# A change to a kernel

A Trainium2 kernel in raw Bass. Each change is traced through the code before it is run; then its result is given, and at the end why.

## The inputs

From the reference program:

~~~python
kernel_name = 'mk_adaln_d2_jaxref_r8_28c836'
~~~

The reference program's inputs, by name, type and shape:

~~~text
L0_attn_x: float32 [8, 256, 128]
L0_attn_w_qkv: float32 [384, 128]
L0_attn_w_gated: float32 [128, 128]
L0_attn_w_proj: float32 [128, 128]
L0_attn_gn_weight: float32 [128]
L0_attn_gn_bias: float32 [128]
L0_ffn_Wg: float32 [128, 8]
L0_ffn_W1: float32 [8, 128, 512]
L0_ffn_b1: float32 [8, 512]
L0_ffn_W2: float32 [8, 512, 128]
L0_ffn_b2: float32 [8, 128]
L0_c: float32 [8, 128]
L0_wmod: float32 [128, 768]
L1_attn_Wq: float32 [128, 128]
L1_attn_Wk: float32 [128, 128]
L1_attn_Wv: float32 [128, 128]
L1_attn_Wo: float32 [128, 128]
L1_ffn_router_w: float32 [8, 128]
L1_ffn_router_b: float32 [8]
L1_ffn_gate_w: float32 [8, 512, 128]
L1_ffn_up_w: float32 [8, 512, 128]
L1_ffn_down_w: float32 [8, 128, 512]
L1_c: float32 [8, 128]
L1_wmod: float32 [128, 768]
~~~

## The kernel

This version passes the check below. Parts that the changes do not touch are left out, as marked.

~~~python
from contextlib import ExitStack
import numpy as np
import concourse.bass as bass
from concourse import mybir
F32 = mybir.dt.float32
BF16 = mybir.dt.bfloat16
I32 = mybir.dt.int32
U32 = mybir.dt.uint32
ALU = mybir.AluOpType
ACT = mybir.ActivationFunctionType
AX_X = mybir.AxisListType.X
P = 128
NB, T, C = 8, 256, 128
H, HD = 16, 8
E, F = 8, 512
TOK = NB * T
NT = TOK // P
KT = T // P
FK = F // P
CHOICES = 2
TILES = (CHOICES * TOK + E * (P - 1)) // P
RING = 4
PEEL = TILES % RING + RING
TURNS = (TILES - PEEL) // RING - 1
# ... lines 25 to 29 left out
STACKS = 4
TWO_ONES = float(np.array([0x3F803F80], np.uint32).view(np.float32)[0])
CONST_COLS = [("ident", P), ("causal", P), ("same_head", P),
              ("head_avg", P), ("before", P), ("iota", P), ("expert_id", P), ("restart", P),
              ("steps128", 16), ("trash", TILES), ("tile_id", 32), ("pid1", 1)]
# ... lines 35 to 39 left out
D_MAJOR = np.arange(C).reshape(H, HD).T.reshape(-1)
def shape_constants():
# ... lines 42 to 59 left out
    put("ident", np.eye(P))
    put("causal", p[:, None] <= p[None, :])
    put("same_head", h[:, None] == h[None, :])
    put("head_avg", (h[:, None] == h[None, :]) / HD)
    put("before", p[:, None] < p[None, :])
    put("iota", p[None, :])
    put("expert_id", (p // NT)[None, :])
    put("restart", (p % NT != 0)[None, :])
    put("steps128", (P * np.arange(16))[None, :])
    put("trash", CHOICES * TOK + 1 + P * np.arange(TILES)[None, :] + p[:, None])
    put("tile_id", np.arange(2 * NT)[None, :])
    put("pid1", (p + 1)[:, None])
    return out.astype(np.float32), rotary.astype(np.float32)
LAYER0_TOTAL = {
    **dict.fromkeys(("x_t_ps", "h_t", "v_ps", "x_mid", "out_ps", "w_out", "o_t", "h_mul",
# ... lines 75 to 81 stand in the diff
    "pv_": 4 * NB, "slot_ps": CHOICES * NT, "hot_lane": CHOICES * NT, "hot_vals": 2, "gb_bc": 16,
    **{f"mod_bc{r}": 16 * NB // 4 for r in range(4)},
    "h_stored": 16 * NB // 2, "parts_out": 16 * NB // 2, "stacked": 96 * NB // 2, "pair_in": 32 * NB // 2,
    "y_out": 64 * NB // 2, "y_in": 16 * NB // 2,
}
def exists(n):
    return not isinstance(n, int) or 0 <= n < TILES
def all_tiles(eng, step):
    for n in range(PEEL):
        step(n, n % RING, n // RING)
    with eng.Fori(0, TURNS) as i:
        for u in range(PEEL, PEEL + RING):
            step(i * RING + u, u % RING, i + u // RING)
    for n in range(TILES - RING, TILES):
        step(n, n % RING, n // RING)
def split_layer(name):
    for at in (-1, -3):
        for base in (name[:at], name[:at - 1]):
            if base in LAYER0_TOTAL and name[at] in "01":
                return base, int(name[at]), name[at:][1:]
    return name, 0, ""
class Named(dict):
# ... lines 104 to 109 left out
def at_least(eng, sem, count, base=0):
    if not isinstance(count, int) or count > 0:
        eng.wait_ge(sem, count + base)
def cnt(b):
    return max(0, min(b + 1, NB))
def adaln_layers(nc, ins, out):
    ctx = ExitStack()
    with ctx:
        def sb(name, shape, dt=F32):
            return ctx.enter_context(nc.sbuf_tensor(name, [P] + shape, dt))
# ... lines 120 to 122 left out
        sem = Named(lambda name: handle["%s%s" % split_layer(name)[::2]])
        base = Named(lambda name: LAYER0_TOTAL[split_layer(name)[0]] * split_layer(name)[1]
                     if split_layer(name)[0] in LAYER0_TOTAL else 0)
        X = sb("X", [NT, C])
# ... lines 127 to 129 left out
        mod_pad = sb("mod_pad", [P])
        mod_t = mod_pad[:, 0:2 * 6 * NB].rearrange("p (l k b) -> p l k b", l=2, k=6)
        mod_rows = sb("mod_rows", [C])
        ones = sb("ones", [P])
        ones_b = sb("ones_b", [P], BF16)
        before_b = sb("before_b", [P], BF16)
        iota_b = sb("iota_b", [P], BF16)
        ident_b = sb("ident_b", [P], BF16)
        half_neg = sb("half_neg", [2])
        w_qk = sb("w_qk", [2 * C])
        w_v = sb("w_v", [C])
        w_proj = sb("w_proj", [C])
        gn = sb("gn", [2])
        router_w = sb("router_w", [2, E])
        router_b = sb("router_b", [E])
# ... lines 145 to 151 stand in the diff
        var_eps = sb("var_eps", [2, KT])
        rstd = sb("rstd", [2, KT])
        xh = sb("xh", [2, 2, KT, C])
        h_t = sb("h_t", [2, T])
        h_tok = sb("h_tok", [2, KT, C])
        h2_t = sb("h2_t", [T])
        rot = sb("rot", [2, 2 * T])
        qk = sb("qk", [3, 2 * T])
        rest = sb("rest", [2, 2 * T])
        parts = sb("parts", [2, PARTS, 2 * T], BF16)
        stack_q = sb("stack_q", [STACKS, H * T], BF16)
        stack_k = sb("stack_k", [STACKS, H * T], BF16)
        V = sb("V", [5, KT, H * 9 + 24])
        probs = sb("probs", [4, 512])
        y_pad = sb("y_pad", [2, 4 * T])
# ... lines 167 to 175 left out
        mod_bc = sb("mod_bc", [4, 3 * C])
        gb_bc = sb("gb_bc", [NB, C])
        w_out = sb("w_out", [2, C])
# ... lines 179 to 182 left out
        logits = sb("logits", [E, NT])
# ... lines 184 to 190 left out
        picked_b = sb("picked_b", [E, NT], BF16)
        tiles_before_b = sb("tiles_before_b", [E, NT], BF16)
        total_b = sb("total_b", [E], BF16)
        over = sb("over", [E, 16])
        n_tiles = sb("n_tiles", [E])
        tile_end = sb("tile_end", [E])
        tile_start = sb("tile_start", [E])
# ... lines 198 to 203 left out
        tile_exp_f = sb("tile_exp_f", [TILES])
        tile_exp = sb("tile_exp", [TILES], I32)
        ident_lo = sb("ident_lo", [TILES])
        ident_all = sb("ident_all", [TILES])
        empty = sb("empty", [TILES])
        empty_at = sb("empty_at", [TILES])
        wrap = sb("wrap", [TILES])
        src_f = sb("src_f", [TILES])
        src_row = sb("src_row", [TILES], U32)
        dst_row = sb("dst_row", [TILES], U32)
        h_tmp = sb("h_tmp", [KT, C])
        gate_tmp = sb("gate_tmp", [3, 2 * 2, NB])
        neg_mask = sb("neg_mask", [P], BF16)
        def guests(host, host_dt, layout):
            axes = "abcd"[:len(host.shape) - 1]
            flat = host[(slice(None),) * len(host.shape)]
            if len(axes) > 1:
                flat = flat.rearrange(f"p {' '.join(axes)} -> p ({' '.join(axes)})")
            if host_dt == BF16:
                flat = flat.bitcast(F32)
            views, at = [], 0
            for shape, dt in layout:
                words = int(np.prod(shape)) // (2 if dt == BF16 else 1)
                v = flat[:, at:at + words]
                at += words
                v = v.bitcast(dt) if dt != F32 else v
                if len(shape) > 1:
                    names = [f"n{i}" for i in range(len(shape))]
                    v = v.rearrange(f"p ({' '.join(names)}) -> p {' '.join(names)}", **dict(zip(names, shape)))
                views.append(v)
            return views
        (mod_w,) = guests(stack_q[:, STACKS - 1, :], BF16, [([2, 6 * C], F32)])
        sgate, y_state = guests(stack_q[:, STACKS - 1, :], BF16, [([6, T], F32), ([3, P], F32)])
        (w_now,) = guests(stack_q[:, STACKS - 1, :], BF16, [([2, 2, F], F32)])
        hid_t, hid_g = guests(stack_k[:, STACKS - 1, :], BF16, [([2, F], F32)] * 2)
        rotary, w_qks, w_gate, state, k_tok = guests(
# ... lines 240 to 245 stand in the diff
        x_rows, y_rows, x_t, r_eq, r_idx, second, picked, upto = guests(
            probs, F32, [([RING, C], F32), ([RING, C], F32), ([2, P], F32)] + [([E, NT], F32)] * 5)
        B2, pick, place, place_c = guests(y_pad, F32, [([E, C], F32), ([CHOICES, E, NT], F32)] + [([E, NT], F32)] * 2)
        bank = [ctx.enter_context(nc.psum_tensor(f"bank{i}", [P, 512], F32)) for i in range(4)]
        pair = [ctx.enter_context(nc.psum_tensor(f"pair{i}", [P, 1024], F32)) for i in range(2)]
        P0, P1, P2, Y0 = bank
        HIDDEN = P1[:, :], P2[:, :]
        UP = Y0[:, :], pair[0][:, 0:512]
        Y_ROWS = pair[0][:, 512:512 + C], pair[1][:, 0:C]
        parts_d = dram("parts_d", [2, 2, PARTS, 2, HD, H * T], BF16)
        y_d = dram("y_d", [2, 2, HD + 1, H, T])
        den_d = dram("den_d", [2, H, T])
        max_d = dram("max_d", [2, 2 * H, T], BF16)
        mod_d = dram("mod_d", [P, C])
        h_d = [dram(f"h_d{l}", [TOK, C]) for l in range(2)]
        ye_d = [dram(f"ye_d{l}", [CHOICES * TOK + TILES * P, C]) for l in range(2)]
# ... lines 262 to 272 left out
        LAG = {0: dict(scores=2, back=4, route=5, last=6), 1: dict(scores=2, max_rows=3, probs=4, dens=5, back=6, route=7, last=7)}
# ... lines 274 to 279 left out
        def _(sp):
# ... lines 281 to 295 left out
            sp.dma_start(router_b[:, :], ins["router_b"].rearrange("(a e) -> a e", a=1).broadcast_to((P, E)))\
              .then_inc(sem["late_in"], 16)
            def store_h(l, b):
                sp.wait_ge(sem[f"h_tok{l}"], base[f"h_tok{l}"] + 2 * (b + 1))
                sp.dma_start(h_d[l][b * T:(b + 1) * T, :].rearrange("(k p) c -> p k c", p=P), h_tok[:, b % 2])\
                  .then_inc(sem[f"h_stored{l}_{b % 2}"], 16)
            def store_parts(l, b):
                sp.wait_ge(sem[f"part3_{l}"], base[f"part3_{l}"] + b + 1)
                d = parts_d[l, b % 2]
                at_least(sp, sem[f"stacked{l}_{b % 2}"], 96 * (b // 2), base[f"stacked{l}_{b % 2}"])
                sp.dma_start(d.rearrange("a s d (h t) -> (d h) (a s) t", t=T),
                             parts[:, b % 2, :, :].rearrange("p a (s t) -> p (a s) t", s=2))\
                  .then_inc(sem[f"parts_out{l}_{b % 2}"], 16)
            def load_stacks(l, b):
                d = parts_d[l, b % 2]
                sp.wait_ge(sem[f"parts_out{l}_{b % 2}"], base[f"parts_out{l}_{b % 2}"] + 16 * (b // 2 + 1))
                if l == 0 and b < STACKS - 1:
                    sp.wait_ge(sem[f"stack_q_set"], b + 1)
                    sp.wait_ge(sem[f"stack_k_set"], b + 1)
                if l == 1 and b == STACKS - 1:
                    sp.wait_ge(sem["stack_q_set"], STACKS)
                    sp.wait_ge(sem["stack_k_set"], STACKS)
# ... lines 318 to 323 left out
                for k_part, n in ((0, 3), (1, 2), (2, 1)):
                    sp.dma_start(stack_q[row:row + n * HD, r, :], d[0:n, 0]).then_inc(sem[f"stacked{l}_{b % 2}"], 16)
                    k_src = d[k_part:k_part + 1, 1]
                    sp.dma_start(stack_k[row:row + n * HD, r, :], k_src.broadcast_to((n, HD, H * T)) if n > 1 else k_src)\
                      .then_inc(sem[f"stacked{l}_{b % 2}"], 16)
                    row += n * HD
            def unpad_y(l, b):
# ... lines 331 to 336 left out
                for j in range(4):
                    dst = y_d[l, b % 2, 0:rows].rearrange("d (g j) t -> j d g t", j=4)[j]
                    src = y_pad[32 * j:32 * j + rows, b % 2, :]
                    sp.dma_start(dst, src.rearrange("d (g t) -> d g t", g=4)).then_inc(sem[f"y_out{l}_{b % 2}"], 16)
            def load_y(l, b):
                sp.wait_ge(sem[f"y_out{l}_{b % 2}"], base[f"y_out{l}_{b % 2}"] + 64 * (b // 2 + 1))
                at_least(sp, sem[f"o_t{l}"], cnt(b - 3), base[f"o_t{l}"])
                sp.dma_start(y_t[:, b % 3, :], y_d[l, b % 2, 0:HD].rearrange("d h t -> (d h) t"))\
                  .then_inc(sem[f"y_in{l}_{b % 2}"], 16)
# ... lines 346 to 365 left out
            def load_pair(l, b):
                if b == 0:
                    for r in range(RING):
                        sp.wait_ge(sem[f"scattered{r}_{l}"],
                                   base[f"scattered{r}_{l}"] + LAYER0_TOTAL[f"scattered{r}"])
                at_least(sp, sem[f"mixed{l}"], 2 * cnt(b - 2), base[f"mixed{l}"])
                src = ye_d[l][0:CHOICES * TOK, :].rearrange("(a b k p) c -> b p a k c", a=CHOICES, k=KT, p=P)[b]
                for a in range(CHOICES):
                    sp.dma_start(y_pair[:, b % 2, a], src[:, a]).then_inc(sem[f"pair_in{l}_{b % 2}"], 16)
# ... lines 375 to 377 left out
            def load_mod(l, b):
# ... lines 379 to 383 left out
                sp.dma_start(mod_bc[:, b % 4, :].rearrange("p (k c) -> p k c", k=3),
                             mod_of(l, slice(2, 5), b).broadcast_to((P, 3, C))).then_inc(sem[f"mod_bc{b % 4}_{l}"], 16)
            def load_gb(l):
                if l == 1:
                    sp.wait_ge(sem["mix3_0"], NB)
                sp.dma_start(gb_bc[:, :, :], mod_of(l, 5, slice(0, NB)).broadcast_to((P, NB, C))).then_inc(sem[f"gb_bc{l}"], 16)
# ... lines 390 to 446 left out
        def _(pe):
            def transpose_x(l, b):
# ... lines 449 to 451 left out
                for k in range(KT):
                    i = pe.transpose(P0[:, k * P:(k + 1) * P], xh[:, 0, b % 2, k], const("ident"))
                i.then_inc(sem[f"x_t_ps{l}"], 1)
            def project_qk(l, b):
# ... lines 456 to 458 left out
                for side in range(2):
                    i = pe.matmul(P0[:, side * T:(side + 1) * T], w_qk[:, side * C:(side + 1) * C], h_t[:, b % 2],
                                  start=True, stop=True)
                i.then_inc(sem[f"qk_ps{l}"], 1)
            def project_qks(b):
                at_least(pe, sem["gn_avg"], cnt(b - 4))
                for side in range(2):
                    i = pe.matmul(P1[:, side * T:(side + 1) * T], w_qks[:, side * C:(side + 1) * C], h_t[:, b % 2],
# ... lines 467 to 475 left out
            def retention_scores(b, g):
# ... lines 477 to 480 left out
                for n in range(8):
                    at = (8 * (g % 2) + n) * T + ch * P
                    i = pe.matmul(pair[g % 2][:, n * P:(n + 1) * P], stack_k[:, r, at:at + P], stack_q[:, r, at:at + P],
# ... lines 484 to 498 left out
            def keys_to_tokens(b):
# ... lines 500 to 502 left out
                pe.transpose(P1[:, 0:P], qk[:, b % 3, T:T + P], const("ident")).then_inc(sem["k_tok_ps"], 1)
            def key_value_state(b):
                pe.wait_ge(sem["k_tok"], b + 1)
                at_least(pe, sem["rot_a"], cnt(b + 2))
                v = V[:, b % 5, 0, 0:C].rearrange("p (h d) -> p d h", d=HD)
                pe.matmul(P0[:, 0:C], k_tok[:, :], v, start=True, stop=True).then_inc(sem["state_ps"], 1)
            def state_to_y(b):
                pe.wait_ge(sem["state"], b + 1)
                at_least(pe, sem["gated0"], cnt(b + 2))
                pe.matmul(P2[:, 0:P], state[:, :], qk[:, b % 3, P:T], start=True, stop=True).then_inc(sem["y_state_ps"], 1)
# ... lines 513 to 523 left out
            def transpose_h2(l, b):
                pe.wait_ge(sem[f"h_tok{l}"], base[f"h_tok{l}"] + 2 * (b + 1))
                for k in range(KT):
                    i = pe.transpose(P0[:, k * P:(k + 1) * P], h_tok[:, b % 2, k], const("ident"))
                i.then_inc(sem[f"h2_ps{l}"], 1)
            def route_logits(l, b):
# ... lines 530 to 532 left out
                for k in range(KT):
                    i = pe.matmul(P1[:, k * E:(k + 1) * E], h2_t[:, k * P:(k + 1) * P], router_w[:, l, :],
# ... lines 535 to 538 left out
            for l in range(2):
                for k in range(6):
                    i = pe.matmul(P2[:, (6 * l + k) * NB:(6 * l + k + 1) * NB], mod_w[:, l, k * C:(k + 1) * C],
# ... lines 542 to 597 left out
            def routing(l):
# ... lines 599 to 601 left out
                    pe.wait_ge(sem["bf16_consts"], 4)
                flat = lambda t: t[:, :, :].rearrange("p e i -> p (e i)")
                pe.matmul(P0[:, 0:P], before_b[:, :], flat(picked_b), start=True, stop=False)
                pe.matmul(P0[:, 0:P], ones_b[:, :], flat(tiles_before_b), start=False, stop=True)\
                  .then_inc(sem[f"ranks_ps{l}"], 1)
                pe.wait_ge(sem[f"total_b{l}"], base[f"total_b{l}"] + 1)
                pe.matmul(P1[:, 0:E], ones_b[:, :], total_b[:, :], start=True, stop=True).then_inc(sem[f"counts_ps{l}"], 1)
                pe.wait_ge(sem[f"hot_vals{l}"], base[f"hot_vals{l}"] + 2)
                for n in range(CHOICES * NT):
                    pe.wait_ge(sem[f"hot_lane{l}"], base[f"hot_lane{l}"] + n + 1)
                    pe.matmul(P2[:, 0:2 * TILES], hot_lane[:, n % 4, :], hot_vals[:, n].rearrange("p a j -> p (a j)"),
                              start=(n == 0), stop=(n == CHOICES * NT - 1)).then_inc(sem[f"slot_ps{l}"], 1)
            def expert_tiles(l):
                def transpose_rows(n, r, uses):
                    pe.wait_ge(sem[f"gathered{r}_{l}"], base[f"gathered{r}_{l}"] + 16 * (uses + 1))
# ... lines 617 to 635 stand in the diff
                    first(n, r)
                    if exists(n + 1):
# ... lines 638 to 645 stand in the diff
            routing(0)
            expert_tiles(0)
            half = [[pair[i][:, k * 512:(k + 1) * 512] for k in range(2)] for i in range(2)]
            def max_scores(b, g):
                ps = half[0][g % 2]
                if g == 0:
                    pe.wait_ge(sem[f"stacked1_{b % 2}"], base[f"stacked1_{b % 2}"] + 96 * (b // 2 + 1))
                at_least(pe, sem["maxed"], 12 * b + g - 1)
                r = b % STACKS
                if g < 4:
                    cells = [(4 * g + n, 0, P) for n in range(4)]
                else:
                    cells = [(2 * (g - 4) + n, P, T) for n in range(2)]
                for n, (h, t0, keys) in enumerate(cells):
                    i = pe.matmul(ps[:, n * keys:(n + 1) * keys], stack_q[0:MAX_ROW, r, h * T + t0:h * T + t0 + P],
# ... lines 661 to 663 left out
                for n, at in enumerate(diag_blocks):
                    i = pe.matmul(ps[:, at:at + P], ident_b[:, :], neg_mask[:, :], start=False, stop=(n == len(cells) - 1),
# ... lines 666 to 747 left out
        def _(ve):
            def norm_stats(l, which, b):
                tag = f"{l}_{which}"
                for k in range(KT):
                    ve.bn_stats(stats[:, which, k], X[:, b * KT + k, :]).then_inc(sem[f"stats{tag}"], 1)
                ve.wait_ge(sem[f"stats{tag}"], base[f"stats{tag}"] + 2 * (b + 1))
                for k in range(KT):
                    ve.bn_aggr(mv[:, which, k], stats[:, which, k]).then_inc(sem[f"mv{tag}"], 1)
                ve.wait_ge(sem[f"mv{tag}"], base[f"mv{tag}"] + 2 * (b + 1))
                ve.tensor_scalar(var_eps[:, which, :], mv[:, which, :, 1], EPS, None, ALU.add).then_inc(sem[f"var{tag}"], 1)
            def norm_apply(l, which, b):
                tag = f"{l}_{which}"
                ve.wait_ge(sem[f"rstd{tag}"], base[f"rstd{tag}"] + b + 1)
                if which == 0:
# ... lines 762 to 764 left out
                for k in range(KT):
                    ve.tensor_scalar(xh[:, which, b % 2, k], X[:, b * KT + k, :], mv[:, which, k, 0:1], rstd[:, which, k:k + 1],
                                     ALU.subtract, ALU.mult).then_inc(sem[f"xh{tag}"], 1)
            def read_logits(l, b):
                ve.wait_ge(sem[f"logits_ps{l}"], base[f"logits_ps{l}"] + b + 1)
                dst = logits[:, :, b * KT:(b + 1) * KT].rearrange("p e k -> p k e")
                src = P1[:, 0:KT * E].rearrange("p (k e) -> p k e", e=E)
                if l == 0:
                    ve.tensor_copy(dst, src).then_inc(sem[f"logits{l}"], 1)
                else:
                    ve.tensor_tensor(dst, src, router_b[:, :].unsqueeze(1).broadcast_to((P, KT, E)), ALU.add)\
                      .then_inc(sem[f"logits{l}"], 1)
            def add_to_x(l, b):
                ve.wait_ge(sem[f"out_ps{l}"], base[f"out_ps{l}"] + b + 1)
                xs = X[:, b * KT:(b + 1) * KT, :]
                ve.tensor_tensor(xs, P1[:, 0:T].rearrange("p (k c) -> p k c", k=KT), xs, ALU.add)\
# ... lines 781 to 789 left out
            def group_stats(b):
# ... lines 791 to 793 left out
                ve.tensor_tensor(y[:, P:T], y[:, P:T], y_state[:, b % 3, :], ALU.add).then_inc(sem["y_sum"], 1)
# ... lines 795 to 800 left out
                ve.scalar_tensor_tensor(out=gn_mv[:, 1:2], in0=gn_mv[:, 0:1], scalar=gn_mv[:, 0:1], in1=gn_mv[:, 1:2],
                                        op0=ALU.mult, op1=ALU.add).then_inc(sem["gn_sq"], 1)
            def group_var(b):
# ... lines 804 to 807 left out
                ve.tensor_scalar(gn_ve[:, 1:2], gn_ve[:, 0:1], -1.0, EPS, ALU.mult, ALU.add).then_inc(sem["gn_var"], 1)
# ... lines 809 to 820 left out
            def rotate(b):
# ... lines 822 to 825 left out
                ve.tensor_tensor(rot[:, 0], P0[:, :], rotary[:, 0], ALU.mult).then_inc(sem["rot_a"], 1)
                ve.wait_ge(sem["qks_ps"], b + 1)
                ve.tensor_tensor(rot[:, 1], P1[:, :], rotary[:, 1], ALU.mult).then_inc(sem["rot_b"], 1)
            def mask_state(b):
                ve.wait_ge(sem["state_ps"], b + 1)
                at_least(ve, sem["y_state_ps"], b)
                ve.tensor_tensor(state[:, :], P0[:, 0:C], const("same_head"), ALU.mult).then_inc(sem["state"], 1)
# ... lines 833 to 845 left out
            ve.tensor_scalar(ready[:, :, :, 1], raw[:, :, :, 1], 1.0, None, ALU.add).then_inc(sem["mod_t"], 1)
# ... lines 847 to 855 left out
            ve.tensor_tensor(ready[:, :, :, 2], pos, low, ALU.add).then_inc(sem["mod_t"], 1)
# ... lines 857 to 894 left out
            def routing(l):
# ... lines 896 to 901 left out
                over_e = lambda t: t.unsqueeze(1).broadcast_to((P, E, NT))
# ... lines 903 to 906 left out
                ids = const("expert_id").rearrange("p (e i) -> p e i", e=E)
                for choice, (src, top) in enumerate(((L, r_max), (second[:, :, :], r_max2))):
                    if choice == 1:
                        done(ve.scalar_tensor_tensor(out=second[:, :, :], in0=pick[:, 0], scalar=-BIG, in1=L,
                                                     op0=ALU.mult, op1=ALU.add))
                    done(ve.tensor_reduce(top[:, :], by_tile(src), AX_X, ALU.max))
                    done(ve.tensor_tensor(r_eq[:, :, :], src, over_e(top[:, :]), ALU.is_equal))
                    done(ve.scalar_tensor_tensor(out=r_idx[:, :, :], in0=r_eq[:, :, :], scalar=-64.0, in1=ids,
                                                 op0=ALU.mult, op1=ALU.add))
# ... lines 916 to 918 left out
                done(ve.tensor_tensor(picked[:, :, :], pick[:, 0], pick[:, 1], ALU.add))
                ve.tensor_copy(picked_b[:, :, :], picked[:, :, :]).then_inc(sem[f"picked_b{l}"], 1)
                flat = lambda t: t[:, :, :].rearrange("p e i -> p (e i)")
                done(ve.tensor_tensor_scan(flat(upto), const("restart"), flat(picked), 0.0, ALU.mult, ALU.add))
# ... lines 923 to 926 left out
                done(ve.tensor_tensor(over[:, :, :], P1[:, 0:E].unsqueeze(2).broadcast_to((P, E, 16)),
                                      const("steps128").unsqueeze(1).broadcast_to((P, E, 16)), ALU.is_gt))
                done(ve.tensor_reduce(n_tiles[:, :], over[:, :, :], AX_X, ALU.add))
                done(ve.tensor_tensor_scan(tile_end[:, :], ones[:, 0:E], n_tiles[:, :], 0.0, ALU.mult, ALU.add))
                done(ve.tensor_tensor(tile_start[:, :], tile_end[:, :], n_tiles[:, :], ALU.subtract))
                ve.wait_ge(sem[f"ranks_ps{l}"], base[f"ranks_ps{l}"] + 1)
                done(ve.scalar_tensor_tensor(out=place[:, :, :], in0=tile_start[:, :].unsqueeze(2).broadcast_to((P, E, NT)),
                                             scalar=float(P), in1=P0[:, 0:P].rearrange("p (e i) -> p e i", e=E),
                                             op0=ALU.mult, op1=ALU.add))
                for choice in range(CHOICES):
                    done(ve.tensor_tensor(place_c[:, :, :], pick[:, choice], place[:, :, :], ALU.mult))
                    done(ve.tensor_reduce(slot[:, choice * NT:(choice + 1) * NT], by_tile(place_c[:, :, :]), AX_X, ALU.add))
# ... lines 939 to 943 left out
                done(ve.tensor_tensor(hot_tile[:, :, :], slot_tile[:, :].unsqueeze(2).broadcast_to((P, CHOICES * NT, TILES)),
                                      const("iota")[:, 0:TILES].unsqueeze(1).broadcast_to((P, CHOICES * NT, TILES)),
# ... lines 946 to 948 left out
                ve.tensor_tensor(hot_vals[:, :, 1, :], hot_tile[:, :, :],
                                 const("tile_id").unsqueeze(2).broadcast_to((P, CHOICES * NT, TILES)), ALU.mult)\
# ... lines 951 to 955 left out
                done(ve.tensor_tensor(ended[:, :, :], tile_end[:, :].unsqueeze(1).broadcast_to((P, TILES, E)),
                                      const("iota")[:, 0:TILES].unsqueeze(2).broadcast_to((P, TILES, E)), ALU.is_le))
                done(ve.tensor_reduce(tile_exp_f[:, :], ended[:, :, :], AX_X, ALU.add))
                ve.tensor_scalar(tile_exp[:, :], tile_exp_f[:, :], float(E - 1), None, ALU.min).then_inc(sem[f"tile_exp{l}"], 1)
                ve.wait_ge(sem[f"slot_ps{l}"], base[f"slot_ps{l}"] + CHOICES * NT)
                done(ve.tensor_copy(ident_lo[:, :], P2[:, 0:TILES]))
                done(ve.scalar_tensor_tensor(out=ident_all[:, :], in0=P2[:, TILES:2 * TILES], scalar=float(P), in1=ident_lo[:, :],
                                             op0=ALU.mult, op1=ALU.add))
                done(ve.tensor_scalar(wrap[:, :], ident_all[:, :], TOK + 0.5, -float(TOK), ALU.is_gt, ALU.mult))
                done(ve.scalar_tensor_tensor(out=src_f[:, :], in0=wrap[:, :], scalar=-1.0, in1=ident_all[:, :],
                                             op0=ALU.add, op1=ALU.add))
                ve.tensor_scalar(src_row[:, :], src_f[:, :], 0.0, None, ALU.max).then_inc(sem[f"src_row{l}"], 1)
                done(ve.tensor_scalar(empty[:, :], ident_all[:, :], 0.5, None, ALU.is_lt))
                done(ve.tensor_tensor(empty_at[:, :], empty[:, :], const("trash"), ALU.mult))
                ve.scalar_tensor_tensor(out=dst_row[:, :], in0=empty_at[:, :], scalar=-1.0, in1=ident_all[:, :],
                                        op0=ALU.add, op1=ALU.add).then_inc(sem[f"dst_row{l}"], 1)
                ve.wait_ge(sem[f"gap_exp{l}"], base[f"gap_exp{l}"] + 1)
                done(ve.tensor_scalar(gap_den[:, :], gap_exp[:, :], 1.0, None, ALU.add))
# ... lines 974 to 1024 stand in the diff
                for k in range(KT):
                    ve.wait_ge(sem[f"mix1_{l}"], base[f"mix1_{l}"] + 2 * b + k + 1)
                    at_least(ve, sem[f"mix3_{l}"], b, base[f"mix3_{l}"])
                    ve.scalar_tensor_tensor(out=y_mix2[:, k, :], in0=y_pair[:, b % 2, 1, k],
                                            scalar=weight[:, 1, b * KT + k:b * KT + k + 1], in1=y_mix[:, k, :],
                                            op0=ALU.mult, op1=ALU.add).then_inc(sem[f"mixed{l}"], 1)
            def mix_into_x(l, b):
                ve.wait_ge(sem[f"mix3_{l}"], base[f"mix3_{l}"] + b + 1)
                xs = X[:, b * KT:(b + 1) * KT, :]
                ve.tensor_tensor(xs, xs, y_mix3[:, :, :], ALU.add).then_inc(sem[f"mixed_x{l}"], 1)
            routing(0)
            expert_tiles(0)
            def max_of(b, g):
                ve.wait_ge(sem["scores_max"], 12 * b + g + 1)
                if g == 0:
# ... lines 1040 to 1055 left out
            def rest_of_qk(b):
                ve.wait_ge(sem["part1_1"], base["part1_1"] + b + 1)
                at_least(ve, sem["part3_1"], cnt(b - 2), base["part3_1"])
                ve.tensor_tensor(rest[:, b % 2, :], P0[:, :], parts[:, b % 2, 0, :], ALU.subtract).then_inc(sem["rest1_1"], 1)
# ... lines 1060 to 1106 left out
        def _(act):
            def modulate(l, b):
# ... lines 1109 to 1112 left out
                act.activation(h_t[:, b % 2], P0[:, 0:T], ACT.Identity, bias=mod_t[:, l, 0, b:b + 1],
                               scale=mod_t[:, l, 1, b:b + 1]).then_inc(sem[f"h_t{l}"], 1)
            def keep_y(b, ch):
                act.copy(y_pad[:, b % 2, :].rearrange("p (g c t) -> p c g t", g=4, c=KT)[:, ch],
                         Y0[:, :].rearrange("p (g t) -> p g t", g=4)).then_inc(sem["y_pad0"], 1)
            def first_part(l, b):
                at_least(act, sem[f"parts_out{l}_{b % 2}"], 16 * (b // 2), base[f"parts_out{l}_{b % 2}"])
                if l == 0:
                    act.wait_ge(sem["qk0"], b + 1)
                    act.copy(parts[:, b % 2, 0, :], qk[:, b % 3, :]).then_inc(sem["part1_0"], 1)
                else:
                    act.wait_ge(sem["qk_ps1"], base["qk_ps1"] + b + 1)
                    act.copy(parts[:, b % 2, 0, :], P0[:, :]).then_inc(sem["part1_1"], 1)
            def second_part(l, b):
                act.wait_ge(sem[f"rest1_{l}"], base[f"rest1_{l}"] + b + 1)
                act.copy(parts[:, b % 2, 1, :], rest[:, b % 2, :]).then_inc(sem[f"part2_{l}"], 1)
            def keep_h2(l, b):
                act.wait_ge(sem[f"h2_ps{l}"], base[f"h2_ps{l}"] + b + 1)
                at_least(act, sem[f"logits_ps{l}"], b, base[f"logits_ps{l}"])
                act.copy(h2_t[:, :], P0[:, 0:T]).then_inc(sem[f"h2_t{l}"], 1)
# ... lines 1133 to 1135 left out
            act.activation(sc_t[:, :, :], c_t[:, :, :], ACT.Silu).then_inc(sem["silu_c"], 1)
            act.wait_ge(sem["mod_rows_ps"], 1)
            act.copy(mod_rows[:, :], P1[:, 0:P]).then_inc(sem["mod_rows"], 1)
            act.dma_start(W1[:, :, :], ins["w1"].rearrange("e c f -> c e f")).then_inc(sem["experts0_in"], 16)
            act.dma_start(W2[:, :, :, :], ins["w2"].rearrange("e (k p) c -> p e k c", p=P)).then_inc(sem["experts0_in"], 16)
            act.dma_start(B1[:, :, :], ins["b1"]).then_inc(sem["experts0_in"], 16)
            act.dma_start(W_up[:, :, :], ins["up_w"].rearrange("e c f -> c e f")).then_inc(sem["up_in"], 16)
            for s in STEPS[0]:
# ... lines 1144 to 1147 left out
                if m is not None:
                    act.wait_ge(sem["k_tok_ps"], m + 1)
                    at_least(act, sem["state_ps"], m)
                    act.copy(k_tok[:, :], P1[:, 0:P]).then_inc(sem["k_tok"], 1)
                if z is not None:
                    act.wait_ge(sem["gn_avg_ps"], z + 1)
                    at_least(act, sem["gn_b"], z)
                    act.copy(gn_avg[:, :], P1[:, 0:2]).then_inc(sem["gn_avg"], 1)
                if a is not None:
# ... lines 1157 to 1161 left out
                    act.copy(V[:, a % 5, :, 0:C], P2[:, 0:T].rearrange("p (k c) -> p k c", k=KT)).then_inc(sem["v_0"], 1)
                    at_least(act, sem["o_t0"], cnt(a - 6))
                    act.activation(sgate[:, a % 6, :], P2[:, T:2 * T], ACT.Silu).then_inc(sem["gated0"], 1)
                if m is not None:
                    act.wait_ge(sem["pv_0"], 4 * m + 2)
                    at_least(act, sem[f"y_out0_{m % 2}"], 64 * (m // 2))
                    keep_y(m, 0)
                    act.wait_ge(sem["y_state_ps"], m + 1)
                    at_least(act, sem["y_sum"], cnt(m - 3))
                    act.copy(y_state[:, m % 3, :], P2[:, 0:P]).then_inc(sem["y_state"], 1)
                if a is not None:
                    second_part(0, a)
                if m is not None:
                    act.wait_ge(sem["pv_0"], 4 * m + 4)
                    keep_y(m, 1)
                if y is not None:
                    keep_h2(0, y)
# ... lines 1179 to 1197 stand in the diff
                act.activation(gap_exp[:, :], gap[:, :], ACT.Exp).then_inc(sem[f"gap_exp{l}"], 1)
            def mix1(l, b):
                act.wait_ge(sem[f"pair_in{l}_{b % 2}"], base[f"pair_in{l}_{b % 2}"] + 32 * (b // 2 + 1))
                act.wait_ge(sem[f"weights{l}"], base[f"weights{l}"] + 1)
                for k in range(KT):
                    at_least(act, sem[f"mixed{l}"], 2 * (b - 1) + k + 1, base[f"mixed{l}"])
                    act.activation(y_mix[:, k, :], y_pair[:, b % 2, 0, k], ACT.Copy, scale=weight[:, 0, b * KT + k:b * KT + k + 1])\
                       .then_inc(sem[f"mix1_{l}"], 1)
            for r in range(2):
                act.wait_ge(sem[f"y_out0_{r}"], 64 * (NB // 2))
            b2 = ins["b2"].rearrange("(a e) c -> a (e c)", a=1)
            act.dma_start(B2[:, :, :].rearrange("p e c -> p (e c)"), b2.broadcast_to((P, E * C))).then_inc(sem["experts0_in"], 16)
# ... lines 1210 to 1216 stand in the diff
                b = stages(1, s)
                a, w, y, mx = b["front"], b["probs"], b["route"], b["max_rows"]
                def keep_v():
                    act.wait_ge(sem["v_ps1"], base["v_ps1"] + a + 1)
                    if a == 0:
                        act.wait_ge(sem["v_ones"], 1)
                    at_least(act, sem["pv_1"], 12 * cnt(a - 5), base["pv_1"])
                    act.copy(V[:, a % 5, :, 0:9 * H].rearrange("p k (h e) -> p k h e", e=9)[:, :, :, 0:HD],
                             P1[:, 0:T].rearrange("p (k h d) -> p k h d", k=KT, d=HD)).then_inc(sem["v_1"], 1)
                if s == -1:
                    mix1(0, 0)
                    mix1(0, 1)
                for g in range(12):
                    if w is not None:
                        act.wait_ge(sem["scores_exp"], 12 * w + g + 1)
# ... lines 1232 to 1236 left out
                    if g == 1 and mx is not None:
                        act.wait_ge(sem["max_t_ps"], mx + 1)
                        at_least(act, sem[f"max_out{mx % 2}"], 16 * (mx // 2))
                        act.copy(max_t[0:2 * H, mx % 2, :], P1[0:2 * H, 0:P].bitcast(BF16)).then_inc(sem["max_t"], 1)
# ... lines 1241 to 1248 left out
                    if g == 8 and w is not None:
                        act.wait_ge(sem["pv_1"], base["pv_1"] + 12 * w + 6)
                        at_least(act, sem[f"y_out1_{w % 2}"], 64 * (w // 2), base[f"y_out1_{w % 2}"])
                        act.copy(y_pad[:, w % 2, 0:512], Y0[:, :]).then_inc(sem["y_pad1"], 1)
                    if g == 9 and y is not None:
                        keep_h2(1, y)
                if w is not None:
                    act.wait_ge(sem["pv_1"], base["pv_1"] + 12 * w + 12)
                    act.copy(y_pad[:, w % 2, 512:1024], P2[:, :]).then_inc(sem["y_pad1"], 1)
# ... lines 1258 to 1262 left out
        def _(gp):
            def inverse_root(l, which, b):
                gp.wait_ge(sem[f"var{l}_{which}"], base[f"var{l}_{which}"] + b + 1)
                gp.tensor_tensor(rstd[:, which, :], var_eps[:, which, :], half_neg[:, :], ALU.pow)\
                  .then_inc(sem[f"rstd{l}_{which}"], 1)
            def modulate_rows(l, b):
                gp.wait_ge(sem[f"xh{l}_1"], base[f"xh{l}_1"] + 2 * (b + 1))
                gp.wait_ge(sem[f"mod_bc{b % 4}_{l}"], base[f"mod_bc{b % 4}_{l}"] + 16 * (b // 4 + 1))
                wide = lambda k: mod_bc[:, b % 4, k * C:(k + 1) * C].unsqueeze(1).broadcast_to((P, KT, C))
                at_least(gp, sem[f"h_stored{l}_{b % 2}"], 16 * (b // 2), base[f"h_stored{l}_{b % 2}"])
# ... lines 1273 to 1275 left out
                gp.tensor_tensor(h_tok[:, b % 2], h_tmp[:, :, :], wide(1), ALU.add).then_inc(sem[f"h_tok{l}"], 2)
            def scale_w_out(l, b):
# ... lines 1278 to 1281 left out
                gp.wait_ge(sem[f"mod_bc{b % 4}_{l}"], base[f"mod_bc{b % 4}_{l}"] + 16 * (b // 4 + 1))
                at_least(gp, sem[f"out_ps{l}"], cnt(b - 2), base[f"out_ps{l}"])
                gp.tensor_tensor(w_out[:, b % 2, :], w_proj[:, :], mod_bc[:, b % 4, 0:C], ALU.mult).then_inc(sem[f"w_out{l}"], 1)
            def rest0(b):
                gp.wait_ge(sem["part1_0"], b + 1)
                gp.tensor_tensor(rest[:, b % 2, :], qk[:, b % 3, :], parts[:, b % 2, 0, :], ALU.subtract).then_inc(sem["rest1_0"], 1)
# ... lines 1288 to 1293 left out
            gp.memset(stack_k[:, 0, :].bitcast(F32), TWO_ONES).then_inc(sem["stack_k_set"], 1)
# ... lines 1295 to 1303 left out
                gp.memset(stack_k[:, r, :].bitcast(F32), TWO_ONES).then_inc(sem["stack_k_set"], 1)
                gp.memset(stack_q[:, r, :].bitcast(F32), 0.0).then_inc(sem["stack_q_set"], 1)
            for s in STEPS[0]:
# ... lines 1307 to 1312 left out
                if a is not None:
# ... lines 1314 to 1316 left out
                    gp.tensor_tensor(qk[:, a % 3, :], rot[:, 0], rot[:, 1], ALU.add).then_inc(sem["qk0"], 1)
# ... lines 1318 to 1335 left out
            def expert_tiles(l):
                def gather(n):
                    at_least(gp, sem[f"x_t_e_ps{l}"], n - RING + 1, base[f"x_t_e_ps{l}"])
                    gp.indirect_dma_start(out=x_rows[:, n % RING, :], out_offset=None, in_=h_d[l],
                                          in_offset=bass.IndirectOffsetOnAxis(ap=src_row[:, n:n + 1], axis=0))\
                      .then_inc(sem[f"gathered{n % RING}_{l}"], 16)
                def scatter(n):
                    gp.wait_ge(sem[f"y_rows{l}"], base[f"y_rows{l}"] + n + 1)
                    gp.indirect_dma_start(out=ye_d[l], out_offset=bass.IndirectOffsetOnAxis(ap=dst_row[:, n:n + 1], axis=0),
                                          in_=y_rows[:, n % RING, :], in_offset=None)\
                      .then_inc(sem[f"scattered{n % RING}_{l}"], 16)
                gp.wait_ge(sem[f"src_row{l}"], base[f"src_row{l}"] + 1)
                for r in range(2):
                    gp.wait_ge(sem[f"h_stored{l}_{r}"], base[f"h_stored{l}_{r}"] + 16 * (NB // 2))
                for n in range(RING):
                    gather(n)
                gp.wait_ge(sem[f"dst_row{l}"], base[f"dst_row{l}"] + 1)
                for n in range(TILES):
                    if n >= 1 and n + RING - 1 < TILES:
                        gather(n + RING - 1)
                    scatter(n)
            def mix3(l, b):
# ... lines 1358 to 1361 left out
                gp.tensor_tensor(y_mix3[:, :, :], y_mix2[:, :, :], gb_bc[:, b, :].unsqueeze(1).broadcast_to((P, KT, C)),
# ... lines 1363 to 1365 left out
            for s in STEPS[1]:
# ... lines 1367 to 1374 left out
                for g in range(12):
                    if w is not None:
                        gp.wait_ge(sem["exped"], 12 * w + g + 1)
                        _, s0, t0, cols = exp_cells(g)[0]
# ... lines 1379 to 1403 left out
def kernel(**inputs):
# ... lines 1405 to 1407 left out
    pair_swap = np.arange(C) ^ 1
    w_qkv = a["L0_attn_w_qkv"]
    q_w, k_w, v_w = w_qkv[0:C], w_qkv[C:2 * C], w_qkv[2 * C:]
    order, swapped = D_MAJOR, pair_swap[D_MAJOR]
    consts, rotary = shape_constants()
    arrays = {
# ... lines 1414 to 1424 left out
        "w1": a["L0_ffn_W1"], "b1": a["L0_ffn_b1"].reshape(E, FK, P).transpose(2, 0, 1), "w2": a["L0_ffn_W2"], "b2": a["L0_ffn_b2"],
# ... lines 1426 to 1437 left out
    out = nc.dram_tensor("out_x", (NB, T, C), F32, kind="ExternalOutput").ap()
# ... lines 1439 to 1441 left out
~~~

## The check

Each version is built for the chip and then run in the instruction-level simulator with its race detector on. The run must end, and the outputs must be finite and agree with the reference within bounds. A version can fail by a data race, a semaphore race, a deadlock, NaN or inf, wrong values, a read of memory that it has not written, or a refusal by the build. The simulator fills memory that was never written with NaN and refuses most reads of bytes that still belong to an earlier tile. The race detector takes semaphore waits and drains, with what follows from them, as order. Queue order serves between TensorE's matmuls and transposes, except in the row-tile case below; on another engine it does not order a compute instruction's write after an earlier compute instruction's read, whatever the distance. It also counts as data races, when nothing orders them, two engines on one PSUM bank and 32-partition quadrant, reads included; two matmuls from different row tiles of one tiling mode into one bank and quadrant; and two Pool instructions in which different Q7 cores both read or both write the same 16 partitions, the cores being counted from each operand's start partition. A wait on an engine's compute instruction covers its earlier compute instructions. Most reads of SBUF or PSUM bytes last written under another tensor's name are refused, padding included.

## Change 1, to the kernel above

~~~diff
--- before.py
+++ after.py
@@ -75,7 +75,8 @@
                      "h2_ps", "h2_t", "logits_ps", "logits", "qk_ps", "part1_", "rest1_", "part2_", "part3_", "var", "rstd",
                      "mix3_", "mixed_x", "v_"), NB),
     **dict.fromkeys(("stats", "mv", "xh", "h_tok", "y_pad", "mix1_", "mixed"), 2 * NB),
-    **dict.fromkeys(("x_t", "x_t_e_ps", "hidden_ps", "w_now", "hid_t", "y_ps", "y_rows"), TILES),
+    **dict.fromkeys(("x_t", "x_t_e_ps", "hidden_ps", "act_hid", "hid_t", "y_ps", "y_rows"), TILES),
+    "w_now": 2 * TILES, "w2_now": 2 * TILES,
     **{f"{way}{r}": 16 * ((TILES - r + RING - 1) // RING) for way in ("gathered", "scattered") for r in range(RING)},
     **dict.fromkeys(("ranks_ps", "counts_ps", "total_b", "picked_b", "tiles_before_b", "src_row", "dst_row", "tile_exp",
                      "gap", "gap_exp", "weights"), 1),
@@ -145,7 +146,7 @@
         W1 = sb("W1", [E, F])
         W_up = sb("W_up", [E, F])
         B1 = sb("B1", [E, FK])
-        b_now = sb("b_now", [2, FK])
+        b_now = sb("b_now", [RING, FK])
         W2 = sb("W2", [E, FK, C])
         stats = sb("stats", [2, KT, 6])
         mv = sb("mv", [2, KT, 2])
@@ -240,6 +241,7 @@
             stack_k[:, STACKS - 1, :], BF16, [([2, 2 * T], F32), ([2 * C], F32), ([C], F32), ([C], F32), ([C], F32)])
         y_mix, y_mix2, y_mix3, den_bc, max_t = guests(
             qk, F32, [([KT, C], F32)] * 3 + [([2, T], F32), ([2, T], BF16)])
+        w2_now, b2_now = guests(qk, F32, [([2, FK, C], F32), ([2, C], F32)])
         (y_pair,) = guests(rot, F32, [([2, CHOICES, KT, C], F32)])
         hot_vals, hot_lane = guests(parts, BF16, [([CHOICES * NT, 2, TILES], BF16), ([4, P], BF16)])
         hot_tile, ended = guests(rest, F32, [([CHOICES * NT, TILES], BF16), ([TILES, E], F32)])
@@ -617,19 +619,24 @@
                     pe.transpose(P0[:, 0:P], x_rows[:, r, :], const("ident")).then_inc(sem[f"x_t_e_ps{l}"], 1)
                 def first(n, r):
                     pe.wait_ge(sem[f"x_t{l}"], base[f"x_t{l}"] + n + 1)
-                    pe.wait_ge(sem[f"w_now{l}"], base[f"w_now{l}"] + n + 1)
+                    pe.wait_ge(sem[f"w_now{l}"], base[f"w_now{l}"] + 2 * n + 2)
+                    if l == 0:
+                        at_least(pe, sem["act_hid0"], n - 1)
                     at_least(pe, sem[f"hid_t{l}"], n - 1, base[f"hid_t{l}"])
                     for which, (banks, done) in enumerate(((HIDDEN, f"hidden_ps{l}"), (UP, "up_ps"))[:l + 1]):
                         for k in range(FK):
-                            i = pe.matmul(banks[r % 2][:, k * P:(k + 1) * P], w_now[:, r % 2, which, k * P:(k + 1) * P],
+                            at = banks if l == 1 or k < FK // 2 else UP
+                            i = pe.matmul(at[r % 2][:, k * P:(k + 1) * P], w_now[:, r % 2, which, k * P:(k + 1) * P],
                                           x_t[:, r % 2, :], start=True, stop=True)
                         i.then_inc(sem[done], 1)
                 def second(n, r):
-                    expert = pe.value_load(tile_exp[0:1, bass.ds(n, 1)], min_val=0, max_val=E - 1)
                     at_least(pe, sem[f"y_rows{l}"], n - 1, base[f"y_rows{l}"])
+                    pe.wait_ge(sem[f"w2_now{l}"], base[f"w2_now{l}"] + (n + 1) * (2 - l))
+                    if l == 0:
+                        pe.wait_ge(sem["act_hid0"], n + 1)
                     pe.wait_ge(sem[f"hid_t{l}"], base[f"hid_t{l}"] + n + 1)
                     for k in range(FK):
-                        i = pe.matmul(Y_ROWS[r % 2], hid_t[:, r % 2, k * P:(k + 1) * P], W2[:, bass.ds(expert, 1), k, :],
+                        i = pe.matmul(Y_ROWS[r % 2], hid_t[:, r % 2, k * P:(k + 1) * P], w2_now[:, r % 2, k, :],
                                       start=(k == 0), stop=(k == FK - 1))
                     i.then_inc(sem[f"y_ps{l}"], 1)
                 def step(n, r, uses):
@@ -638,8 +645,6 @@
                         transpose_rows(n + 1, (r + 1) % RING, uses + (r + 1) // RING)
                     if exists(n - 1):
                         second(n - 1, (r - 1) % RING)
-                pe.wait_ge(sem[f"tile_exp{l}"], base[f"tile_exp{l}"] + 1)
-                pe.wait_ge(sem[f"experts{l}_in"], 64 if l == 0 else 32)
                 transpose_rows(0, 0, 0)
                 all_tiles(pe, step)
                 second(TILES - 1, (TILES - 1) % RING)
@@ -974,51 +979,43 @@
                 done(ve.reciprocal(weight[:, 0, :], gap_den[:, :]))
                 ve.tensor_tensor(weight[:, 1, :], gap_exp[:, :], weight[:, 0, :], ALU.mult).then_inc(sem[f"weights{l}"], 1)
             def expert_tiles(l):
-                def expert_of(n):
-                    return ve.value_load(tile_exp[0:1, bass.ds(n, 1)], min_val=0, max_val=E - 1)
-                def copy_weights(n, r):
-                    e = expert_of(n)
+                def copy_second(n, r):
+                    e = ve.value_load(tile_exp[0:1, bass.ds(n, 1)], min_val=0, max_val=E - 1)
+                    ve.tensor_copy(w2_now[:, r % 2], W2[:, bass.ds(e, 1), :, :].rearrange("p e k c -> p (e k) c"))\
+                      .then_inc(sem[f"w2_now{l}"], 1)
                     if l == 0:
-                        ve.tensor_copy(b_now[:, r % 2, :], B1[:, bass.ds(e, 1), :]).then_inc(sem["b_now"], 1)
-                        ve.tensor_copy(w_now[:, r % 2, 0, :], W1[:, bass.ds(e, 1), :]).then_inc(sem["w_now0"], 1)
-                    else:
-                        ve.tensor_copy(w_now[:, r % 2, 0, :], W1[:, bass.ds(e, 1), :]).then_inc(sem["gate_now"], 1)
-                        ve.tensor_copy(w_now[:, r % 2, 1, :], W_up[:, bass.ds(e, 1), :]).then_inc(sem["w_now1"], 1)
+                        ve.tensor_copy(b2_now[:, r % 2, :], B2[:, bass.ds(e, 1), :]).then_inc(sem["w2_now0"], 1)
                 def keep_rows(n, r, uses):
                     if l == 0:
-                        e = expert_of(n)
+                        ve.wait_ge(sem["w2_now0"], 2 * n + 2)
+                    at_least(ve, sem[f"scattered{r}_{l}"], 16 * uses, base[f"scattered{r}_{l}"])
                     ve.wait_ge(sem[f"y_ps{l}"], base[f"y_ps{l}"] + n + 1)
-                    at_least(ve, sem[f"scattered{r}_{l}"], 16 * uses, base[f"scattered{r}_{l}"])
                     if l == 0:
-                        ve.tensor_tensor(y_rows[:, r, :], Y_ROWS[r % 2], B2[:, bass.ds(e, 1), :], ALU.add)\
-                          .then_inc(sem["y_rows0"], 1)
+                        ve.tensor_tensor(y_rows[:, r, :], Y_ROWS[r % 2], b2_now[:, r % 2, :], ALU.add).then_inc(sem["y_rows0"], 1)
                     else:
                         ve.tensor_copy(y_rows[:, r, :], Y_ROWS[r % 2]).then_inc(sem["y_rows1"], 1)
                 def step(n, r, uses):
                     at_least(ve, sem[f"y_ps{l}"], n - 1, base[f"y_ps{l}"])
                     if l == 0:
+                        ve.wait_ge(sem["w_now0"], 2 * n + 2)
                         ve.wait_ge(sem["hidden_ps0"], n + 1)
-                        ve.wait_ge(sem["b_now"], n + 1)
-                        for k in range(FK):
+                        for k in range(FK // 2):
                             i = ve.tensor_scalar(hid_t[:, r % 2, k * P:(k + 1) * P], HIDDEN[r % 2][:, k * P:(k + 1) * P],
-                                                 b_now[:, r % 2, k:k + 1], 0.0, ALU.add, ALU.max)
+                                                 b_now[:, r, k:k + 1], 0.0, ALU.add, ALU.max)
                         i.then_inc(sem["hid_t0"], 1)
                     else:
+                        ve.wait_ge(sem["act_hid1"], base["act_hid1"] + n + 1)
                         ve.wait_ge(sem["up_ps"], n + 1)
-                        ve.wait_ge(sem["hid_g"], n + 1)
                         ve.tensor_tensor(hid_t[:, r % 2, :], UP[r % 2], hid_g[:, r % 2, :], ALU.mult).then_inc(sem["hid_t1"], 1)
                     if exists(n - 1):
                         keep_rows(n - 1, (r - 1) % RING, uses - (r == 0))
                     if l == 0:
-                        ve.wait_ge(sem["hid_t0"], n + 1)
-                    if exists(n + 2):
-                        copy_weights(n + 2, r)
+                        at_least(ve, sem["y_rows0"], n)
+                    if exists(n + 1):
+                        copy_second(n + 1, r + 1)
                 ve.wait_ge(sem[f"tile_exp{l}"], base[f"tile_exp{l}"] + 1)
                 ve.wait_ge(sem[f"experts{l}_in"], 64 if l == 0 else 32)
-                if l == 1:
-                    ve.wait_ge(sem["up_in"], 16)
-                copy_weights(0, 0)
-                copy_weights(1, 1)
+                copy_second(0, 0)
                 all_tiles(ve, step)
                 keep_rows(TILES - 1, (TILES - 1) % RING, (TILES - 1) // RING)
             def mix(l, b):
@@ -1179,19 +1176,45 @@
             def expert_tiles(l):
                 def keep_x_t(n, r):
                     act.wait_ge(sem[f"x_t_e_ps{l}"], base[f"x_t_e_ps{l}"] + n + 1)
+                    act.copy(x_t[:, r % 2, :], P0[:, 0:P]).then_inc(sem[f"x_t{l}"], 1)
+                def copy_first(n, r, e):
                     if l == 0:
-                        at_least(act, sem["hidden_ps0"], n - 1)
+                        act.copy(b_now[:, r, :], B1[:, bass.ds(e, 1), :].rearrange("p e k -> p (e k)")).then_inc(sem["w_now0"], 1)
+                        act.copy(w_now[:, r % 2, 0, :], W1[:, bass.ds(e, 1), :].rearrange("p e f -> p (e f)"))\
+                           .then_inc(sem["w_now0"], 1)
                     else:
-                        at_least(act, sem["up_ps"], n - 1)
-                    act.copy(x_t[:, r % 2, :], P0[:, 0:P]).then_inc(sem[f"x_t{l}"], 1)
+                        act.copy(w_now[:, r % 2, 0, :], W1[:, bass.ds(e, 1), :].rearrange("p e f -> p (e f)"))\
+                           .then_inc(sem["w_now1"], 1)
+                        act.copy(w_now[:, r % 2, 1, :], W_up[:, bass.ds(e, 1), :].rearrange("p e f -> p (e f)"))\
+                           .then_inc(sem["w_now1"], 1)
+                def expert_of(n):
+                    return act.value_load(tile_exp[0:1, bass.ds(n, 1)], min_val=0, max_val=E - 1)
                 def step(n, r, uses):
+                    e = expert_of(n + 2) if exists(n + 2) else None
+                    if l == 0:
+                        act.wait_ge(sem["w_now0"], 2 * n + 2)
+                        act.wait_ge(sem["hidden_ps0"], n + 1)
+                        at_least(act, sem["y_ps0"], n - 1)
+                        for k in range(FK // 2, FK):
+                            i = act.activation(hid_t[:, r % 2, k * P:(k + 1) * P], UP[r % 2][:, k * P:(k + 1) * P],
+                                               ACT.Relu, bias=b_now[:, r, k:k + 1])
+                        i.then_inc(sem["act_hid0"], 1)
+                    else:
+                        at_least(act, sem["hid_t1"], n - 1, base["hid_t1"])
+                        act.wait_ge(sem["hidden_ps1"], base["hidden_ps1"] + n + 1)
+                        act.activation(hid_g[:, r % 2, :], HIDDEN[r % 2], ACT.Silu).then_inc(sem["act_hid1"], 1)
                     if exists(n + 1):
                         keep_x_t(n + 1, r + 1)
-                    if l == 1:
-                        act.wait_ge(sem["hidden_ps1"], base["hidden_ps1"] + n + 1)
-                        at_least(act, sem["hid_t1"], n - 1, base["hid_t1"])
-                        act.activation(hid_g[:, r % 2, :], HIDDEN[r % 2], ACT.Silu).then_inc(sem["hid_g"], 1)
-                keep_x_t(0, 0)
+                    if exists(n + 2):
+                        copy_first(n + 2, (r + 2) % RING, e)
+                act.wait_ge(sem[f"tile_exp{l}"], base[f"tile_exp{l}"] + 1)
+                act.wait_ge(sem[f"experts{l}_in"], 64 if l == 0 else 32)
+                if l == 1:
+                    act.wait_ge(sem["up_in"], 16)
+                for n in range(2):
+                    copy_first(n, n, expert_of(n))
+                    if n == 0:
+                        keep_x_t(0, 0)
                 all_tiles(act, step)
             def gap_exp_of(l):
                 act.wait_ge(sem[f"gap{l}"], base[f"gap{l}"] + 1)
@@ -1210,7 +1233,8 @@
             gap_exp_of(0)
             expert_tiles(0)
             act.wait_ge(sem["y_ps0"], TILES)
-            act.wait_ge(sem["w_now0"], TILES)
+            act.wait_ge(sem["w_now0"], 2 * TILES)
+            act.wait_ge(sem["w2_now0"], 2 * TILES)
             act.dma_start(W1[:, :, :], ins["gate_w"].rearrange("e c f -> c e f")).then_inc(sem["experts1_in"], 16)
             act.dma_start(W2[:, :, :, :], ins["down_w"].rearrange("e (k p) c -> p e k c", p=P)).then_inc(sem["experts1_in"], 16)
             for s in STEPS[1]:
~~~

### Trace

**Step 1, hunks.**
1. `LAYER0_TOTAL`: `act_hid` = TILES, `w_now` and `w2_now` = 2*TILES.
2. `b_now` grows from 2 to RING slots, which is 32 bytes more.
3. `w2_now`, `b2_now` become guests of `qk`.
4. PE: `first` puts k = 2, 3 of layer 0 into UP; `second` reads `w2_now`; the waits on `tile_exp` and `experts` go.
5. VE: copies W2 and B2 (`copy_second`) and does half of the layer-0 ReLU.
6. ACT: copies W1, W_up and B1 (`copy_first`) and does the other ReLU half; `act_hid` replaces `hid_g`.
7. ACT waits on `w_now0` and `w2_now0` before the layer-1 weight DMAs.

**Step 2, constants.** TILES = 5112 // 128 = 39, PEEL = 7, TURNS = 7. The peel covers n = 0..6, the loop 7..34 and the tail 35..38. In the loop n + 2 is at most 36, so `exists` returning True for expressions is right. In the loop r is u % 4, equal to n % 4.

**Step 3, counts.** Layer 0 of `copy_first` increments `w_now0` twice per tile, 78 in all; layer 1 also twice. PE waits `2 * n + 2` over a base of 78. `copy_second` increments `w2_now0` twice, and `w2_now1` once; PE waits `(n + 1) * (2 - l)`. `act_hid` is once per tile in both layers, base 39. `up_ps` is raised only in layer 1. Each of these semaphores is raised by the compute instructions of one engine, so no value can be met by different increments.

**Step 4, guest size.** `qk` is [3, 512], 1536 words. `w2_now` takes 0..1023 and `b2_now` 1024..1279, so it fits. The other layout has `y_mix` at 0, `y_mix2` at 256, `y_mix3` at 512, `den_bc` at 768..1279 and `max_t` from 1280. Those overlaps need checking in time.

**Step 5, does the first `copy_second(0, 0)` overwrite live `qk`?** VE reaches it after `routing(0)`, whose logits need every batch of layer 0. `state_to_y` and `keys_to_tokens` are earlier on PE, and VE waited on `slot_ps0`, which covers them. The ACT and Pool readers feed `part1_0` and `rest1_0`, then the stacks, the scores and the logits. Ordered.

**Step 6, does `mix1(0, 0)` overwrite `w2_now` too soon?** ACT first executes `act.wait_ge(sem["y_ps0"], TILES)` and the `w2_now0` wait, so PE has finished `second(38)` and VE its last copy. `b2_now` is last read by VE in `keep_rows(38)`; `den_bc` belongs to layer-1 attention, which needs X after the scatter of those same rows. In layer 1 `y_mix` waits `pair_in1`, then `scattered`, `y_rows1`, `y_ps1`: tile 38 is in slot 0, the very words of `y_mix`, and that chain covers it. Going into layer 1's experts, old readers of `y_mix`, `y_mix2` and `y_mix3` raise `mixed`, `mix3_` and `mixed_x`, on which the layer-1 activations depend.

**Step 7, PE `first`, layer 0.** n = 0: needs `x_t0` 1 and `w_now0` 2; ACT gives both before its loop. n = 2: writes P1 and Y0, last read by tile 0; waits `act_hid0` 1 and `hid_t0` 1. n = 38: waits 37 on both, so tile 36 has been read. UP[1] is the first bank of pair[0], Y_ROWS[0] its second, so PE and the readers use different banks. P1 and P2 are read by VE only and UP by ACT only. Each matmul carries `start=True, stop=True`, and none accumulates, so clearing `has_written` across the bank costs no finished data; the Trainium skill's PSUM page says it clears bits, not data.

**Step 8, `hidden_ps0`.** The increment sits on k = 3, in UP. Does it cover k = 0, 1 in P1? The TensorE page states that matmuls complete in program order. Yes.

**Step 9, `w_now` reuse.** `copy_first(n + 2)` overwrites slot n % 2. Layer 0 waits `hidden_ps0` n + 1. In layer 1 `hidden_ps1` n + 1 comes before the UP matmuls that read `which = 1`: is that half free? Between them stands `keep_x_t(n + 1, r + 1)`, waiting `x_t_e_ps1` n + 2. That transpose is issued after all of `first(n)`, and a wait on it covers the UP matmuls. Closed for n = 0, 20 and 36; n = 37, 38 copy nothing.

**Step 10, `b_now`.** Tile n + 2 takes slot (n + 2) % 4, last held by tile n - 2. VE's and ACT's reads of it are required by `first(n)` (`hid_t0` and `act_hid0` n - 1), and ACT waited `hidden_ps0` n + 1. Both readers wait `w_now0` 2n + 2, which includes the bias copy. At n = 2 tile 4 enters slot 0, and tile 0 is done.

**Step 11, `x_t` with its wait removed.** Slot (n + 1) % 2 was read by `first(n - 1)`; the transpose of n + 1 lies after it on PE. P0 is rewritten by that transpose only after `first(n)` waited `x_t` n + 1. The removed wait is implied.

**Step 12, `hid_t` and `hid_g`.** Both writers of `hid_t` in layer 0 wait `y_ps0` n - 1; their halves are 0..255 and 256..511. PE waits both counts at n + 1. In layer 1 `hid_g` waits `hid_t1` n - 1 with its base, and VE reads after `act_hid1` n + 1.

**Step 13, VE reuse.** `copy_second(n + 1)` overwrites the slot of tile n - 1. `keep_rows(n - 1)` waited `y_ps` n, and `y_rows0` n closes VE's own read of `b2_now`. `keep_rows` waits `w2_now0` 2n + 2 in its own n before reading `b2_now`. The index r + 1 reaches 4, but only `r % 2` is used.

**Step 14, deadlock.** PE `second(n - 1)` needs `copy_second(n - 1)`, issued in VE step n - 2, and `act_hid0` n, from ACT step n - 1. ACT step n needs `first(n)`, `second(n - 2)` and the transpose of n + 1, all before PE's `second(n - 1)`. VE's `keep_rows(n - 1)` needs that `second`. No cycle. B2's DMA is issued by ACT before it waits for 64.

**Step 15, operands and removed waits.** PE no longer touches `tile_exp`, W2 or the experts directly. ACT and VE wait `tile_exp` and `experts`; ACT also `up_in`. The [P, 1, F] slices are flattened to the shapes of their destinations, `b_now` bias is [P, 1] float32, and ScalarE may read PSUM. W1, W2 and B2 are rewritten after `w_now0` and `w2_now0` reach 78. ACT's reads of `tile_exp` precede ACT work on which layer-1 routing depends. Lines that reset stack slot 3 for layer 1 are left out; the verdict does not rest on them.

**Step 16, weighing.** No fault was found. The riskiest access is the layer-1 overwrite of `w_now[:, r % 2, 1, :]`, closed by `act.wait_ge(sem[f"x_t_e_ps{l}"], base[f"x_t_e_ps{l}"] + n + 1)` in `keep_x_t`. The forecast is that the version passes.

Verdict before the run: it passes the check (chance of passing: 84 in 100).

### Result

The version passed the check.

## Why change 1 passed

A near version failed with a data race:

~~~text
PsumBankConflict: PSUM bank conflict (core 0): Activation READ(bank1) and the earlier DVE READ(bank1) both use PSUM bank 1, partitions 0-31, and nothing orders them: the earlier instruction is DVE instruction #353 and engine Activation is only synchronized with DVE instructions through #343.
[cut]
~~~

From that version to this one:

~~~diff
--- before.py
+++ after.py
@@ -626,5 +626,6 @@
                     for which, (banks, done) in enumerate(((HIDDEN, f"hidden_ps{l}"), (UP, "up_ps"))[:l + 1]):
                         for k in range(FK):
-                            i = pe.matmul(banks[r % 2][:, k * P:(k + 1) * P], w_now[:, r % 2, which, k * P:(k + 1) * P],
+                            at = banks if l == 1 or k < FK // 2 else UP
+                            i = pe.matmul(at[r % 2][:, k * P:(k + 1) * P], w_now[:, r % 2, which, k * P:(k + 1) * P],
                                           x_t[:, r % 2, :], start=True, stop=True)
                         i.then_inc(sem[done], 1)
@@ -1196,5 +1197,5 @@
                         at_least(act, sem["y_ps0"], n - 1)
                         for k in range(FK // 2, FK):
-                            i = act.activation(hid_t[:, r % 2, k * P:(k + 1) * P], HIDDEN[r % 2][:, k * P:(k + 1) * P],
+                            i = act.activation(hid_t[:, r % 2, k * P:(k + 1) * P], UP[r % 2][:, k * P:(k + 1) * P],
                                                ACT.Relu, bias=b_now[:, r, k:k + 1])
                         i.then_inc(sem["act_hid0"], 1)
~~~

The ReLU of layer 0 is now shared: VE takes k = 0, 1 and ACT takes k = 2, 3, with no wait between the two halves. The easiest break was leaving both halves in one PSUM bank.

`at = banks if l == 1 or k < FK // 2 else UP` puts k = 2, 3 into Y0 or the first bank of `pair[0]`, and ACT reads `UP[r % 2]`. VE reads P1 or P2. `Y_ROWS` lies in the second bank of `pair[0]` and in `pair[1]`, so it shares no bank with either. Tile n + 2 refills a pair of banks only after PE has waited on both `act_hid0` and `hid_t0`.

The near version kept all four blocks in `HIDDEN[r % 2]` and let ACT read there too. `hidden_ps0` released both engines at once. Its message reports an Activation READ and DVE READ of bank 1 (P1), partitions 0-31, with no order; likely these are the ACT `activation` and a VE `tensor_scalar`, though the message names only DVE #353.

The rule comes from the message and the PSUM page alike: two engines may not be on one bank and quadrant together, reads included, even at disjoint columns. The page measured ScalarE-read with VectorE-read collisions on trn2; the near version on a chip is not run.

The trace in hindsight. The forecast was right. Step 7 decided it: in layer 0 "P1 and P2 are read by VE only and UP by ACT only", which is exactly what separates this version from the near one. The recounts hold: 39 tiles, a loop over n = 7..34, `w_now0` at 78, and the new `qk` guests ending at word 1279 of 1536. Step 5 rested partly on left-out lines for the layer-0 order, and step 15 leaves the stack slot reset open; the pass shows no fault there in the simulator and settles nothing about the chip. Step 16 ranked the `w_now` overwrite as riskiest, while the near run shows the bank split was the sharper edge.

To carry over. When a change splits the reading of a matmul result between ScalarE and VectorE with no wait between them, check that the two halves do not share a PSUM bank and 32-partition quadrant; disjoint columns of one bank and quadrant do not suffice, even for two reads.
